# A change to a kernel

A Trainium2 kernel in Tile for eight cores. Each change is traced through the code before it is run; then its result is given, and at the end why.

## The inputs

From the reference program:

~~~python
kernel_name = 'mk_flamingo_gated_d1_seqx_r8_244991'
~~~

The reference program's inputs, by name, type and shape, before any split over the cores:

~~~text
x: bfloat16 [2, 512, 128]
ctx_768: bfloat16 [2, 154, 96]
g_xattn: bfloat16 [1]
g_ffn: bfloat16 [1]
L0_xattn_Wq: bfloat16 [128, 128]
L0_xattn_bq: bfloat16 [128]
L0_xattn_Wk: bfloat16 [96, 128]
L0_xattn_bk: bfloat16 [128]
L0_xattn_Wv: bfloat16 [96, 128]
L0_xattn_bv: bfloat16 [128]
L0_xattn_Wo: bfloat16 [128, 128]
L0_xattn_bo: bfloat16 [128]
L0_ffn_gate_w: bfloat16 [128, 8]
L0_ffn_w1: bfloat16 [8, 128, 512]
L0_ffn_b1: bfloat16 [8, 512]
L0_ffn_w2: bfloat16 [8, 512, 128]
L0_ffn_b2: bfloat16 [8, 128]
~~~

## The kernel

This version passes the check below.

~~~python
from concourse import mybir
BF = mybir.dt.bfloat16
F16 = mybir.dt.float16
F32 = mybir.dt.float32
AF = mybir.ActivationFunctionType
OP = mybir.AluOpType
AX = mybir.AxisListType
ET = mybir.EngineType
def input_shard_spec():
    return {
        "x": ("core_a", ("core_b", "hbm"), None),
        "ctx_768": ("core_a", None, None),
    }
def kernel(tc, ins, outs):
    nc = tc.nc
    out = outs[0]
    pe, dve, act, pool, sp = nc.tensor, nc.vector, nc.scalar, nc.gpsimd, nc.sync
    with tc.sbuf_pool(name="sb", bufs=1) as sb, tc.psum_pool(name="ps", bufs=1) as ps:
        def S(shape, dt, name):
            return sb.tile(shape, dt, name=name)
        def P(shape, dt, name, bank):
            return ps.tile(shape, dt, name=name, offset=bank * 2048)
        ident = S([128, 128], BF, "ident")
        onesb = S([128, 128], BF, "onesb")
        cmat = S([128, 128], BF, "cmat")
        x_s = S([128, 128], BF, "x_s")
        c_s = S([77, 192], BF, "c_s")
        wk = S([97, 128], BF, "wk")
        wv = S([97, 128], BF, "wv")
        wq = S([128, 128], BF, "wq")
        wo = S([128, 128], BF, "wo")
        bq = S([128, 1], BF, "bq")
        tie = S([128, 8], BF, "tie")
        bo = S([128, 1], BF, "bo")
        gw = S([128, 8], BF, "gw")
        g2 = S([128, 2], BF, "g2")
        w1 = S([128, 8, 512], BF, "w1")
        w2 = S([128, 8, 4, 128], BF, "w2")
        b1z = S([128, 512], BF, "b1z")
        b2z = S([128, 128], BF, "b2z")
        cT = S([97, 256], BF, "cT")
        Vm = S([128, 4, 160], F16, "Vm")
        Vr = S([128, 4, 32], F16, "Vr")
        OM = S([128, 160], F16, "OM")
        OR = S([128, 32], F16, "OR")
        ohP = S([128, 4, 32], F16, "ohP")
        mask = S([128, 4], F32, "mask")
        mr = S([128, 4], F32, "mr")
        mrd = S([128, 32], F32, "mrd")
        mh = S([128, 16], F32, "mh")
        okm = S([128, 2, 128], BF, "okm")
        ok = S([1, 1], F32, "ok")
        fl = S([1, 1], mybir.dt.int32, "fl")
        acc = S([128, 128], BF, "mine")
        w1_d = ins["L0_ffn_w1"].rearrange("e d h -> d e h")
        w2_d = ins["L0_ffn_w2"].rearrange("e (p c) d -> p e (c d)", c=4)
        Km = [S([128, 128], F16, f"Km{j}") for j in range(4)]
        Pm12 = S([128, 4, 256], BF, "Pm12")
        Pm = [S([128, 4, 128], BF, f"Pm{j}")[:] for j in (0, 3, 4)]
        Pm[1:1] = [Pm12[:, :, 0:128], Pm12[:, :, 128:256]]
        sc = float(8 ** -0.5)
        M = S([128, 264], F16, "M")
        KR = S([128, 16, 32], F16, "KR")
        with tc.manual_schedule(engines={ET.PE, ET.Activation, ET.DVE, ET.Pool, ET.SP}):
            act.preload_act_table_set("natural_log_exp_and_others")
            dve.memset(onesb[:], 1.0)
            sp.dma_start(out=x_s[:], in_=ins["x"][0, :, :])
            sp.dma_start(out=wq[:], in_=ins["L0_xattn_Wq"][:, :])
            sp.dma_start(out=c_s[:], in_=ins["ctx_768"][0, :, :].rearrange("(p t) d -> p (t d)", t=2))
            sp.dma_start(out=wk[0:96, :], in_=ins["L0_xattn_Wk"][:, :])
            sp.dma_start(out=wk[96:97, :], in_=ins["L0_xattn_bk"][:].unsqueeze(0))
            sp.dma_start(out=g2[:, 0:1], in_=ins["g_xattn"][:].unsqueeze(0).to_broadcast([128, 1]))
            sp.dma_start(out=g2[:, 1:2], in_=ins["g_ffn"][:].unsqueeze(0).to_broadcast([128, 1]))
            sp.dma_start(out=wv[0:96, :], in_=ins["L0_xattn_Wv"][:, :])
            sp.dma_start(out=bo[:], in_=ins["L0_xattn_bo"][:].unsqueeze(1))
            pool.affine_select(ident[:], onesb[:], pattern=[[-1, 128]], compare_op=OP.is_equal, fill=0.0, base=0, channel_multiplier=1)
            pool.dma_start(out=bq[:], in_=ins["L0_xattn_bq"][:].unsqueeze(1))
            pool.dma_start(out=wv[96:97, :], in_=ins["L0_xattn_bv"][:].unsqueeze(0))
            pool.memset(b1z[:], -1e30)
            pool.dma_start(out=wo[:], in_=ins["L0_xattn_Wo"][:, :])
            pool.dma_start(out=gw[:], in_=ins["L0_ffn_gate_w"][:, :])
            b1_d = ins["L0_ffn_b1"].rearrange("(i t) h -> t i h", t=2)
            for t in range(2):
                (sp, pool)[t].dma_start(out=b1z[t : t + 103 : 34, :], in_=b1_d[t, :, :])
            pool.memset(OR[:], 0.0)
            for g in range(4):
                pool.memset(OR[32 * g : 32 * g + 26, 8 * g : 8 * g + 8], 1.0)
            for e in range(8):
                pool.memset(tie[:, e : e + 1], -e * 2.0**-31)
            pool.memset(b2z[:], 0.0)
            pool.memset(ohP[:], 0.0)
            for i in range(2):
                e = slice(4 * i, 4 * i + 4)
                sp.dma_start(out=w1[:, e, :], in_=w1_d[:, e, :])
                sp.dma_start(out=w2[:, e, :, :].rearrange("p e c d -> p e (c d)"), in_=w2_d[:, e, :])
            dve.memset(cT[:], 0.0)
            dve.memset(cT[96:97, 0:128], 1.0)
            dve.memset(cT[96:97, 128:256].rearrange("p (g k) -> p g k", g=4)[:, :, 0:26], 1.0)
            dve.memset(Vm[:], 0.0)
            dve.memset(OM[:], 0.0)
            dve.memset(OM[:].rearrange("p (j f) -> p j f", f=40)[:, :, 0:8], 1.0)
            dve.tensor_reduce(mask[:], ident[:].rearrange("p (q j d) -> p j q d", q=4, j=4), AX.XY, OP.add)
            dve.tensor_reduce(mh[:], ident[:].rearrange("p (h d) -> p h d", h=16), AX.X, OP.add)
            dve.tensor_reduce(mr[:], ident[:].rearrange("p (r k) -> p r k", r=4), AX.X, OP.add)
            dve.tensor_copy(mrd[:].rearrange("p (r d) -> p r d", r=4), mr[:].unsqueeze(2).to_broadcast([128, 4, 8]))
            act.activation(cmat[:], ident[:], AF.Copy, bias=-1.0 / 128)
            act.activation(M[:, 0:128], ident[:], AF.Copy, bias=-1.0 / 128)
            act.activation(M[:, 136:264], ident[:], AF.Copy)
            def tokens(t):
                return t.rearrange("d (p i f) -> d i p f", p=16, i=2)
            def halves(t):
                return t.rearrange("d (i p f) -> d i p f", p=16, i=2)
            def dummy(k, t):
                for _ in range(k):
                    pe.matmul(t, lhsT=onesb[:], rhs=onesb[:])
            def dummy_cols(k, t):
                for _ in range(k):
                    for q in range(4):
                        pe.matmul(t[32 * q : 32 * q + 32, :], lhsT=onesb[:, 0:32], rhs=onesb[:], skip_group_check=True)
            p_R = P([128, 4, 128], F32, "p_R", 4)
            p_d = p_R[:, 0, :]
            dummy(16, p_d)
            p_xT = P([128, 128], BF, "p_xT", 0)
            pe.transpose(p_xT[:], x_s[:], ident[:])
            st1 = S([128, 6], F32, "st1")
            ag1 = S([128, 2], F32, "ag1")
            dve.bn_stats(st1[:], x_s[:])
            dve.bn_aggr(ag1[:], st1[:])
            xT = S([128, 128], BF, "xT")
            xTp = S([128, 128], BF, "xTp")
            act.activation(xT[:], p_xT[:], AF.Copy)
            p_cs = P([128, 128], F32, "p_cs", 3)
            dummy(2, p_d)
            pe.matmul(p_cs[:], lhsT=onesb[:], rhs=wq[:])
            ln1 = S([128, 1], F32, "ln1")
            rs1 = S([128, 1], F32, "rs1")
            act.activation(ln1[:], ag1[:, 1:2], AF.Ln, bias=1e-5)
            csm = S([128, 128], F32, "csm")
            dve.tensor_tensor(csm[:], p_cs[:], ag1[:, 0:1].to_broadcast([128, 128]), OP.mult)
            act.activation(rs1[:], ln1[:], AF.Exp, scale=-0.5)
            p_XW = P([128, 128], F32, "p_XW", 2)
            dummy(1, p_d)
            pe.matmul(p_XW[:], lhsT=xT[:], rhs=wq[:])
            p_cT = P([96, 160], BF, "p_cT", 1)
            pe.transpose(p_cT[:, 0:77], c_s[:, 0:96], ident[0:77, 0:77])
            pe.transpose(p_cT[:, 80:157], c_s[:, 96:192], ident[0:77, 0:77])
            XW = S([128, 128], F16, "XW")
            dve.tensor_tensor(XW[:], p_XW[:], csm[:], OP.subtract)
            dg1 = S([128, 128], F16, "dg1")
            dve.tensor_scalar(dg1[:], ident[:], rs1[:], None, OP.mult)
            dve.memset(KR[:, :, 26:32], 0.0)
            ga = S([128, 2], F32, "ga")
            gsn = S([128, 2], F32, "gsn")
            gt = S([128, 2], F32, "gt")
            ge = S([128, 2], F32, "ge")
            gd = S([128, 2], F32, "gd")
            gr = S([128, 2], F32, "gr")
            gn = S([128, 2], F32, "gn")
            cTv = p_cT[:].rearrange("p (t k) -> p t k", t=2)
            act.activation(cT[0:96, 0:128].rearrange("p (t k) -> p t k", t=2), cTv[:, :, 0:64], AF.Copy)
            act.activation(
                cT[0:96, 128:256].rearrange("p (g k) -> p g k", g=4)[:, :, 0:26].rearrange("p g (t k) -> p g t k", t=2),
                cTv[:, :, 64:77].unsqueeze(1).to_broadcast([96, 4, 2, 13]),
                AF.Copy,
            )
            act.activation(halves(xTp[:]), tokens(xT[:]), AF.Copy)
            p_Q = P([128, 128], F32, "p_Q", 5)
            p_K = P([128, 128], F32, "p_K", 7)
            p_V = P([128, 288], F32, "p_V", 6)
            dummy(5, p_d)
            pe.matmul(p_K[:], lhsT=wk[:], rhs=cT[:, 0:128], skip_group_check=True)
            pe.matmul(p_Q[:], lhsT=XW[:], rhs=dg1[:])
            pe.matmul(p_V[:, 256:288], lhsT=wk[:], rhs=cT[:, 128:160], skip_group_check=True)
            QT = S([128, 128], F16, "QT")
            act.activation(QT[:], p_Q[:], AF.Identity, bias=bq[:])
            def keys(j):
                dve.scalar_tensor_tensor(Km[j][:], p_K[:], 1.0, mask[:, j : j + 1].to_broadcast([128, 128]), OP.mult, OP.mult)
            keys(0)
            act.activation(ga[:], g2[:], AF.Abs)
            act.activation(ge[:], ga[:], AF.Exp, scale=-2.0)
            p_S = P([128, 4, 512], F32, "p_S", 0)
            def scores(*js):
                for j in js:
                    for q in range(4):
                        s = slice(32 * q, 32 * q + 32)
                        pe.matmul(p_S[:, q, 128 * j : 128 * j + 128], lhsT=Km[j][s, 0:128], rhs=QT[s, :])
            def exp(p, *js):
                out_p = Pm12[:] if js == (1, 2) else Pm[js[0]]
                act.activation(out_p, p, AF.Exp, scale=sc)
            def values(j, p_Z, p_O):
                kw = dict(stop=j == 3, skip_group_check=True)
                lo, hi = slice(0, 32), slice(32, 128)
                for k in range(3):
                    for q in range(4):
                        s = slice(32 * q, 32 * q + 32)
                        ones, v = (OM[:, 32 * j : 32 * j + 32], Vm[:, q, 32 * j : 32 * j + 32]) if j < 4 else (OR[:], Vr[:, q, :])
                        p = Pm[j][:, q, :]
                        if k == 0:
                            pe.matmul(p_Z[s, :], lhsT=ones, rhs=p[:, hi], start=j == 0, **kw)
                        elif k == 1:
                            pe.matmul(p_O[s, 0:128], lhsT=v, rhs=p, start=j == 0, **kw)
                        else:
                            pe.matmul(p_O[s, 128:160], lhsT=ones, rhs=p[:, lo], start=False, **kw)
            woT = S([128, 128], BF, "woT")
            WoM = S([128, 264], F16, "WoM")
            bog = S([128, 128], F16, "bog")
            Mlo = S([128, 8], BF, "Mlo")
            WoMlo = S([128, 8], BF, "WoMlo")
            dummy(3, p_d)
            scores(0)
            exp(p_S[:, :, 0:128], 0)
            dve.scalar_tensor_tensor(
                KR[:, :, 0:26],
                p_V[:, 256:282].unsqueeze(1).to_broadcast([128, 16, 26]),
                1.0,
                mh[:].unsqueeze(2).to_broadcast([128, 16, 26]),
                OP.mult,
                OP.mult,
            )
            for c in range(4):
                pe.matmul(p_R[:, c, :], lhsT=KR[:, 4 * c : 4 * c + 4, :], rhs=QT[:])
            p_d2 = p_Q[:]
            pe.matmul(p_V[:, 0:128], lhsT=cT[:, 0:128], rhs=wv[:], skip_group_check=True)
            pe.matmul(p_V[:, 128:256], lhsT=cT[:, 128:256], rhs=wv[:], skip_group_check=True)
            exp(p_R[:], 4)
            for j in (1, 2, 3):
                keys(j)
            dve.tensor_copy(
                Vm[:].rearrange("p q (j f) -> p q j f", f=40)[:, :, :, 0:8],
                p_V[:, 0:128].rearrange("p (q j d) -> p q j d", q=4, j=4),
            )
            dve.scalar_tensor_tensor(
                Vr[:],
                p_V[:, 128:256].rearrange("p (c f) -> p c f", c=4),
                1.0,
                mrd[:].unsqueeze(1).to_broadcast([128, 4, 32]),
                OP.mult,
                OP.mult,
            )
            dummy(1, p_d2)
            pe.matmul(p_d2, lhsT=onesb[0:32, :], rhs=onesb[0:32, :])
            scores(1, 2, 3)
            exp(p_S[:, :, 128:384], 1, 2)
            exp(p_S[:, :, 384:512], 3)
            p_oT = P([128, 136], F32, "p_oT", 7)
            pe.matmul(p_oT[:, 0:128], lhsT=wo[:], rhs=ident[:], skip_group_check=True)
            pe.matmul(p_oT[:, 128:136], lhsT=cmat[:], rhs=gw[:], skip_group_check=True)
            dve.tensor_scalar(gsn[:], g2[:], 0.0, 2.0, OP.is_ge, OP.mult)
            dve.tensor_scalar(gd[:], ge[:], 1.0, None, OP.add)
            dve.tensor_copy(woT[:], p_oT[:, 0:128])
            dve.tensor_scalar(M[:, 128:136], p_oT[:, 128:136], 0.5, None, OP.mult)
            dve.tensor_scalar(gn[:], ge[:], -1.0, 1.0, OP.mult, OP.add)
            dve.reciprocal(gr[:], gd[:])
            dve.scalar_tensor_tensor(Mlo[:], p_oT[:, 128:136], 0.5, M[:, 128:136], OP.mult, OP.subtract)
            dve.scalar_tensor_tensor(gn[:], gsn[:], -1.0, gn[:], OP.add, OP.mult)
            dve.tensor_tensor(gt[:], gn[:], gr[:], OP.mult)
            pool.tensor_tensor(bog[:], bo[:].to_broadcast([128, 128]), gt[:, 0:1].to_broadcast([128, 128]), OP.mult)
            pool.dma_start(out=b2z[0:8, :], in_=ins["L0_ffn_b2"][:, :])
            p_Z = P([128, 96], F32, "p_Z", 6)
            p_O = P([128, 160], F32, "p_O", 5)
            p_dw = P([128, 128], F32, "p_dw", 4)[:]
            values(0, p_Z, p_O)
            values(4, p_Z, p_O)
            p_wm = P([128, 264], F32, "p_wm", 7)
            pe.matmul(p_wm[:], lhsT=woT[:], rhs=M[:], start=True, stop=False, skip_group_check=True)
            pe.matmul(p_wm[:, 128:136], lhsT=woT[:], rhs=Mlo[:], start=False, stop=True, skip_group_check=True)
            dummy(4, p_dw)
            dve.tensor_scalar(WoM[:], p_wm[:], gt[:, 0:1], None, OP.mult)
            dve.scalar_tensor_tensor(WoMlo[:], p_wm[:, 128:136], gt[:, 0:1], WoM[:, 128:136], OP.mult, OP.subtract)
            values(1, p_Z, p_O)
            values(2, p_Z, p_O)
            values(3, p_Z, p_O)
            kw = dict(start=False, stop=False, skip_group_check=True)
            def prefix(n):
                p_L = P([128, 136], F32, "p_L" + n, 4)
                p_C = P([128, 128], F32, "p_C" + n, 7)
                p_CT = P([128, 128], F32, "p_CT" + n, 0)
                p_X = P([128, 256], F32, "p_X" + n, 6)
                pe.matmul(p_L[:, 0:8], lhsT=xTp[:], rhs=M[:, 128:136], start=True, stop=False, skip_group_check=True)
                pe.matmul(p_L[:, 0:8], lhsT=xTp[:], rhs=Mlo[:], **kw)
                pe.matmul(p_L[:, 0:8], lhsT=onesb[:], rhs=tie[:], **kw)
                pe.matmul(p_CT[:], lhsT=M[:, 0:128], rhs=xTp[:], start=True, stop=False)
                pe.matmul(p_C[:], lhsT=xTp[:], rhs=M[:, 0:128], start=True, stop=False, skip_group_check=True)
                pe.matmul(p_L[:, 0:8], lhsT=bog[:], rhs=M[:, 128:136], **kw)
                pe.matmul(p_L[:, 0:8], lhsT=bog[:], rhs=Mlo[:], **kw)
                pe.matmul(p_C[:], lhsT=bog[:], rhs=M[:, 0:128], **kw)
                pe.matmul(p_CT[:], lhsT=M[:, 0:128], rhs=bog[:], start=False, stop=False)
                pe.matmul(p_X[:, 0:128], lhsT=xTp[:], rhs=M[:, 136:264], start=True, stop=False, skip_group_check=True)
                pe.matmul(p_X[:, 0:128], lhsT=bog[:], rhs=M[:, 136:264], **kw)
                return p_L, p_C, p_CT, p_X
            def rest(n, oT, p_L, p_C, p_CT, p_X):
                main = n == ""
                p_h = [P([128, 4, 128], F32, f"p_h{i}{n}", i) for i in range(1, 4)]
                pe.matmul(p_C[:], lhsT=oT[:], rhs=WoM[:, 0:128], start=False, stop=True, skip_group_check=True)
                pe.matmul(p_L[:, 0:8], lhsT=oT[:], rhs=WoM[:, 128:136], **kw)
                pe.matmul(p_L[:, 0:8], lhsT=oT[:], rhs=WoMlo[:], start=False, stop=True, skip_group_check=True)
                pe.matmul(p_CT[:], lhsT=WoM[:, 0:128], rhs=oT[:], start=False, stop=True)
                pe.matmul(p_X[:, 0:128], lhsT=oT[:], rhs=WoM[:, 136:264], start=False, stop=True, skip_group_check=True)
                if main:
                    dummy(6, p_h[2][:, 0, :])
                sq = S([128, 128], F32, f"sq{n}")
                ssq = S([128, 1], F32, f"ssq{n}")
                ln2 = S([128, 1], F32, f"ln2{n}")
                rs2 = S([128, 1], F32, f"rs2{n}")
                rs2h = S([128, 1], F16, f"rs2h{n}")
                dmA = S([128, 128], BF, f"dmA{n}")
                xn = S([128, 128], F16, f"xn{n}")
                mx = S([128, 1], F32, f"mx{n}")
                mx2 = S([128, 2], F32, f"mx2{n}")
                mA = S([128, 2], F32, f"mA{n}")
                x1T = S([128, 128], F16, f"x1T{n}")
                ohT = S([128, 128], F16, f"ohT{n}")
                xnT = [S([128, 128], F16, f"xnT{t}{n}") for t in range(2)]
                act.activation(sq[:], p_C[:], AF.Square, accum_out=ssq[:])
                dve.tensor_reduce(mx[:], p_L[:, 0:8], AX.X, OP.max)
                dve.tensor_reduce(mx2[:], p_L[:, 0:8].rearrange("p (i t) -> p t i", t=2), AX.X, OP.max)
                dve.tensor_tensor(
                    ohP[:, :, 0:8],
                    p_L[:, 0:8].unsqueeze(1).to_broadcast([128, 4, 8]),
                    mx[:].unsqueeze(2).to_broadcast([128, 4, 8]),
                    OP.is_equal,
                )
                dve.scalar_tensor_tensor(dmA[:], mx2[:, 1:2].to_broadcast([128, 128]), mx2[:, 0:1], ident[:], OP.is_le, OP.mult)
                dve.tensor_tensor(mA[:], mx2[:], mx[:].to_broadcast([128, 2]), OP.is_equal)
                p_oh = p_X[:, 128:256]
                pe.matmul(p_oh, lhsT=ohP[:].rearrange("p g e -> p (g e)"), rhs=ident[:], skip_group_check=True)
                if main:
                    pool.tensor_scalar(okm[:, 0, :], rZ[:], 1e17, None, OP.is_le)
                    pool.tensor_scalar(okm[:, 1, :], rZ[:], 1e-17, None, OP.is_ge)
                    for t in range(2):
                        pe.matmul(p_L[:, 8:136], lhsT=onesb[:], rhs=okm[:, t, :], start=t == 0, stop=t == 1, skip_group_check=True)
                act.activation(ln2[:], ssq[:], AF.Ln, scale=1.0 / 128, bias=1e-5)
                act.activation(x1T[:], p_CT[:], AF.Copy)
                act.activation(rs2h[:], ln2[:], AF.Exp, scale=-0.5)
                p_h.insert(0, P([128, 4, 128], F32, f"p_h0{n}", 0))
                act.activation(ohT[:], p_oh, AF.Copy)
                act.preload_act_table_set("gelu_and_others")
                p_n = [P([128, 128], F32, f"p_n{t}{n}", (5, 7)[t]) for t in range(2)]
                for t, m in ((0, dmA), (1, ident)):
                    pe.matmul(p_n[t][:], lhsT=rs2h[:].to_broadcast([128, 128]), rhs=m[:])
                if main:
                    pe.matmul(p_h[0][:, 0, 0:32], lhsT=onesb[0:32, :], rhs=onesb[0:32, 0:32])
                dve.tensor_tensor(xnT[0][:], p_n[0][:], x1T[:], OP.mult)
                b1v = b1z[:].rearrange("p (m c) -> p m c", c=4)
                for c in range(4):
                    for i in range(4):
                        s = slice(32 * i, 32 * i + 8)
                        pe.matmul(p_h[i][:, c, :], lhsT=b1v[s, :, c], rhs=ohT[s, :], start=c == 0, stop=False, skip_group_check=True)
                if main:
                    pe.matmul(p_oh[:, 0:1], lhsT=ident[:], rhs=onesb[:, 0:1], skip_group_check=True)
                td = S([128, 8], F32, f"td{n}")
                tr = S([128, 8], F32, f"tr{n}")
                te = S([128, 8], F32, f"te{n}")
                ts = S([128, 1], F32, f"ts{n}")
                tw = S([128, 1], F32, f"tw{n}")
                sg = S([128, 1], F32, f"sg{n}")
                gAB = S([128, 2], F32, f"gAB{n}")
                x1r = S([128, 128], F32, f"x1r{n}")
                dve.tensor_tensor(xn[:], p_n[1][:], x1T[:], OP.mult)
                dve.tensor_tensor(xnT[1][:], xn[:], xnT[0][:], OP.subtract)
                dve.tensor_copy(x1r[:], p_X[:, 0:128])
                hx = S([128, 1], F32, f"hx{n}")
                th = S([128, 8], F32, f"th{n}")
                dve.tensor_copy(rs2[:], rs2h[:])
                dve.scalar_tensor_tensor(hx[:], mx[:], -1.0, rs2[:], OP.mult, OP.mult)
                if main:
                    dve.tensor_reduce(ok[:], p_L[0:1, 8:136], AX.X, OP.min)
                def router():
                    act.activation(th[:], p_L[:, 0:8], AF.Tanh, scale=rs2[:], bias=hx[:])
                    dve.tensor_scalar(td[:], th[:], -1.0, 1.0, OP.mult, OP.add)
                    dve.reciprocal(tr[:], td[:])
                    dve.scalar_tensor_tensor(te[:], th[:], 1.0, tr[:], OP.add, OP.mult)
                    dve.tensor_reduce(ts[:], te[:], AX.X, OP.add)
                    dve.reciprocal(tw[:], ts[:])
                    dve.tensor_tensor(sg[:], tw[:], gt[:, 1:2], OP.mult)
                    dve.tensor_scalar(gAB[:], mA[:], sg[:], None, OP.mult)
                p_B = P([128, 128], F32, f"p_B{n}", 7)
                base = S([128, 128], F32, f"base{n}")
                h = []
                for i, t in ((0, 0), (1, 0), (0, 1), (1, 1), (2, 0), (2, 1), (3, 0), (3, 1)):
                    w1v = w1[:, 2 * i + t, :].rearrange("p (m c) -> p m c", c=4)
                    for c in range(4):
                        pe.matmul(p_h[i][:, c, :], lhsT=w1v[:, :, c], rhs=xnT[t][:], start=False, stop=t == 1 and c == 3, skip_group_check=True)
                    if t == 0:
                        continue
                    hi = S([128, 4, 128], BF, f"h{i}{n}")
                    act.activation(hi[:], p_h[i][:], AF.Gelu)
                    h.append(hi)
                    if i == 0:
                        router()
                pe.matmul(p_B[:], lhsT=ohT[:], rhs=b2z[:], skip_group_check=True)
                dve.scalar_tensor_tensor(base[:], p_B[:], sg[:], x1r[:], OP.mult, OP.add)
                if main:
                    dve.tensor_scalar(fl[:], ok[:], 255.5, None, OP.is_lt)
                p_Y = [P([128, 128], F32, f"p_Y{t}{n}", (5, 6)[t]) for t in range(2)]
                for i, t in ((0, 0), (0, 1), (1, 0), (1, 1), (2, 0), (3, 0), (2, 1), (3, 1)):
                    for c in range(4):
                        pe.matmul(p_Y[t][:], lhsT=h[i][:, c, :], rhs=w2[:, 2 * i + t, c, :], start=i == 0 and c == 0, stop=i == 3 and c == 3)
                accA = S([128, 128], F32, f"accA{n}")
                dve.scalar_tensor_tensor(accA[:], p_Y[0][:], gAB[:, 0:1], base[:], OP.mult, OP.add)
                if main:
                    dve.scalar_tensor_tensor(acc[:], p_Y[1][:], gAB[:, 1:2], accA[:], OP.mult, OP.add)
                else:
                    dve.scalar_tensor_tensor(accA[:], p_Y[1][:], gAB[:, 1:2], accA[:], OP.mult, OP.add)
                    pool.tensor_copy(acc[:], accA[:])
            lim = 10000.0 / sc
            def guarded():
                ma = S([128, 4], F32, "ma")
                mb = S([128, 4], F32, "mb")
                sK = S([128, 512], F32, "sK")
                rK = S([128, 128], F32, "rK")
                mq = S([128, 4, 32], BF, "mq")
                p_Z = P([128, 96], F32, "p_Zg", 6)
                p_O = P([128, 160], F32, "p_Og", 5)
                oT = S([128, 128], F16, "oTg")
                act.preload_act_table_set("natural_log_exp_and_others")
                Zl = S([128, 128], F32, "Zl")
                Zr = S([128, 128], F32, "Zr")
                for q in range(4):
                    s = slice(32 * q, 32 * q + 32)
                    p_a = P([128, 512], F32, f"p_a{q}", 1)
                    p_b = P([128, 512], F32, f"p_b{q}", 2)
                    p_c = P([128, 384], F32, f"p_c{q}", 3)
                    for j in range(4):
                        c = slice(128 * j, 128 * j + 128)
                        pe.matmul(p_a[:, c], lhsT=Km[j][s, :], rhs=QT[s, :], skip_group_check=True)
                        pe.matmul(p_b[:, c], lhsT=QT[s, :], rhs=Km[j][s, :], skip_group_check=True)
                    kr = KR[:, 4 * q : 4 * q + 4, :]
                    pe.matmul(p_c[:, 0:128], lhsT=QT[:], rhs=kr, skip_group_check=True)
                    pe.matmul(p_c[:, 128:256], lhsT=kr, rhs=QT[:], skip_group_check=True)
                    dve.tensor_reduce(ma[:], p_b[:].rearrange("p (j k) -> p j k", j=4), AX.X, OP.max)
                    dve.tensor_reduce(mb[:], p_c[:, 0:128].rearrange("p (j k) -> p j k", j=4)[:, :, 0:26], AX.X, OP.max)
                    dve.tensor_scalar(sK[:], p_a[:], lim, -lim, OP.min, OP.max)
                    dve.tensor_scalar(rK[:], p_c[:, 128:256], lim, -lim, OP.min, OP.max)
                    dve.tensor_tensor(ma[:], ma[:], mb[:], OP.max)
                    dve.tensor_scalar(mq[:], ma[:].unsqueeze(2).to_broadcast([128, 4, 32]), lim, -lim, OP.min, OP.max)
                    for j in range(4):
                        pe.matmul(p_b[:, 128 * j : 128 * j + 128], lhsT=mq[:, j, 0:1].to_broadcast([128, 128]), rhs=ident[:], skip_group_check=True)
                    pe.matmul(p_c[:, 256:384], lhsT=mq[:].rearrange("p j k -> p (j k)"), rhs=ident[:], skip_group_check=True)
                    for a, m in ((sK[:], p_b[:]), (rK[:], p_c[:, 256:384])):
                        dve.tensor_tensor(a, a, m, OP.subtract)
                        dve.tensor_scalar(a, a, 100.0, None, OP.min)
                    for j in range(4):
                        act.activation(Pm[j][:, q, :], sK[:, 128 * j : 128 * j + 128], AF.Exp, scale=sc)
                    act.activation(Pm[4][:, q, :], rK[:], AF.Exp, scale=sc)
                for j in (0, 4, 1, 2, 3):
                    values(j, p_Z, p_O)
                act.activation(Zl[:, 0:32], p_O[:, 128:160], AF.Ln)
                act.activation(Zl[:, 32:128], p_Z[:], AF.Ln)
                act.activation(Zr[:], Zl[:], AF.Exp, scale=-1.0)
                dve.tensor_tensor(halves(oT[:]), tokens(p_O[:, 0:128]), tokens(Zr[:]), OP.mult)
                rest("g", oT, *prefix("g"))
            main = prefix("")
            p_d = P([128, 128], F32, "p_dd", 3)[:]
            lnZ = S([128, 96], F32, "lnZ")
            rZ = S([128, 128], F32, "rZ")
            oT = S([128, 128], F16, "oT")
            dve.reciprocal(rZ[:, 0:32], p_O[:, 128:160])
            act.activation(lnZ[:], p_Z[:], AF.Ln)
            act.activation(rZ[:, 32:128], lnZ[:], AF.Exp, scale=-1.0)
            for c in (slice(0, 4), slice(4, 16)):
                dve.tensor_tensor(halves(oT[:])[:, :, c, :], tokens(p_O[:, 0:128])[:, :, c, :], tokens(rZ[:])[:, :, c, :], OP.mult)
            rest("", oT, *main)
            flag = nc.values_load(fl[0:1, 0:1], engines=[ET.PE, ET.Activation, ET.DVE, ET.Pool], skip_runtime_bounds_check_because="only compared with zero")
            with tc.If(flag != 0, preferred_fallthrough_block=False):
                guarded()
        every = [S([128, 512], BF, f"every{i}") for i in range(2)]
        with tc.collective(replica_groups=[list(range(8))], shared_outs=[t[:] for t in every], sems=2) as cc:
            for i in range(2):
                cc.remote_dma_broadcast_einops(every[i][:], acc[64 * i : 64 * i + 64, :], remote_sem=cc.sems[i], repeat="R (p f) d -> S (R p) (f d)", sizes={"f": 4})
            for i in range(2):
                cc.wait_inc(cc.sems[i], 16, acquire=[every[i][:]])
        o = out[:, :, :].flatten().rearrange("(p i f) -> i p f", i=2, p=128)
        for i in range(2):
            nc.sync.dma_start(out=o[i], in_=every[i][:])
~~~

## The check

Each version is built for the chip and then run in the instruction-level simulator with its race detector on. The run must end, and the outputs must be finite and agree with the reference within bounds. A version can fail by a data race, a semaphore race, a deadlock, NaN or inf, wrong values, a read of memory that it has not written, or a refusal by the build. The simulator fills memory that was never written with NaN and refuses most reads of bytes that still belong to an earlier tile. Tile gives a tile its slot at its first write; tiles of one tag take their slots in the order in which the code first writes them, while other ready work may be reordered; a deadlock over slots is found when the kernel is built. The race detector takes semaphore waits and drains, with what follows from them, as order. Queue order serves between TensorE's matmuls and transposes, except in the row-tile case below; on another engine it does not order a compute instruction's write after an earlier compute instruction's read, whatever the distance. It also counts as data races, when nothing orders them, two engines on one PSUM bank and 32-partition quadrant, reads included; two matmuls from different row tiles of one tiling mode into one bank and quadrant; and two Pool instructions in which different Q7 cores both read or both write the same 16 partitions, the cores being counted from each operand's start partition. A wait on an engine's compute instruction covers its earlier compute instructions. Most reads of SBUF or PSUM bytes last written under another tensor's name are refused, padding included.

## Change 1, to the kernel above

~~~diff
--- before.py
+++ after.py
@@ -239,9 +239,8 @@
             )
             dummy(1, p_d2)
             pe.matmul(p_d2, lhsT=onesb[0:32, :], rhs=onesb[0:32, :])
-            scores(1, 2, 3)
+            scores(1, 2)
             exp(p_S[:, :, 128:384], 1, 2)
-            exp(p_S[:, :, 384:512], 3)
             p_oT = P([128, 136], F32, "p_oT", 7)
             pe.matmul(p_oT[:, 0:128], lhsT=wo[:], rhs=ident[:], skip_group_check=True)
             pe.matmul(p_oT[:, 128:136], lhsT=cmat[:], rhs=gw[:], skip_group_check=True)
@@ -258,13 +257,16 @@
             pool.dma_start(out=b2z[0:8, :], in_=ins["L0_ffn_b2"][:, :])
             p_Z = P([128, 96], F32, "p_Z", 6)
             p_O = P([128, 160], F32, "p_O", 5)
-            p_dw = P([128, 128], F32, "p_dw", 4)[:]
+            p_S3 = P([128, 4, 128], F32, "p_S3", 4)
             values(0, p_Z, p_O)
+            for q in range(4):
+                s = slice(32 * q, 32 * q + 32)
+                pe.matmul(p_S3[:, q, :], lhsT=Km[3][s, 0:128], rhs=QT[s, :])
+            exp(p_S3[:], 3)
             values(4, p_Z, p_O)
             p_wm = P([128, 264], F32, "p_wm", 7)
             pe.matmul(p_wm[:], lhsT=woT[:], rhs=M[:], start=True, stop=False, skip_group_check=True)
             pe.matmul(p_wm[:, 128:136], lhsT=woT[:], rhs=Mlo[:], start=False, stop=True, skip_group_check=True)
-            dummy(4, p_dw)
             dve.tensor_scalar(WoM[:], p_wm[:], gt[:, 0:1], None, OP.mult)
             dve.scalar_tensor_tensor(WoMlo[:], p_wm[:, 128:136], gt[:, 0:1], WoM[:, 128:136], OP.mult, OP.subtract)
             values(1, p_Z, p_O)
~~~

### Trace

1. The hunks, in diff order.
- `scores(1, 2, 3)` becomes `scores(1, 2)`. Columns 384:512 of `p_S` (banks 0 to 3) are no longer written.
- `exp(p_S[:, :, 384:512], 3)` goes. This was the ACT read of those columns and the write of `Pm[3]`.
- `p_dw` (bank 4, `[128, 128]` F32) gives way to `p_S3`, `[128, 4, 128]` F32 in bank 4.
- After `values(0, ...)` come four matmuls from `Km[3]` and `QT` into `p_S3[:, q, :]`, then `exp(p_S3[:], 3)`.
- `dummy(4, p_dw)` goes.

2. Removed columns of `p_S`. Does anything still read 384:512? The reads of `p_S` are `exp(p_S[:, :, 0:128], 0)` and `exp(p_S[:, :, 128:384], 1, 2)`. `scores(0)` writes 0:128 and `scores(1, 2)` writes 128:384 in each bank, so every byte read has been written.

3. Producer of `Pm[3]`. `exp` with `js == (3,)` selects `Pm[3]`. After the insertion at `Pm[1:1]`, the list is Pm0, the two halves of Pm12, Pm3, Pm4, so index 3 is the tile `Pm3`. Input `[128, 4, 128]` matches output `[128, 4, 128]`. Its first reader is `values(3, p_Z, p_O)`, which comes later in the code.

4. Size and slot of `p_S3`. 4 x 128 x 4 bytes = 2048 bytes, exactly bank 4. The earlier tenant is `p_R`, also bank 4, whose last reader is `exp(p_R[:], 4)`; that line precedes the new matmuls, so the release can be met. The next tenant is `p_L` in `prefix("")`, whose first write must follow `exp(p_S3[:], 3)`. Could this form a cycle? PE reaches the new matmuls after `values(0)`, which needs exp 0 and `Vm`. ACT runs exp 0, exp 4, exp 1-2, then exp 3, and none of the first three needs the new matmuls. No cycle appears.

5. Operands of the new matmuls. `Km[3][s, 0:128]` is written by `keys(3)` and `QT` by the `AF.Identity` activation, both earlier in the code. Both operands are F16, and both start at partition 32q. Each is legal: K = 32, M = 128, N = 128, output within one bank.

6. Row tiles, run by hand.
- q = 0: operands on partitions 0:32, row tile 0; output `p_S3[:, 0, :]`, bank 4 bytes 0 to 511, partitions 0 to 127.
- q = 1: partitions 32:64, row tile 32; output bank 4 bytes 512 to 1023, partitions 0 to 127.
- q = 2: partitions 64:96; bytes 1024 to 1535 of bank 4.
- q = 3: partitions 96:128; bytes 1536 to 2047 of bank 4.
All four have the same tile shape, 32 rows by 128 columns, so they share one tiling mode.

7. Does anything separate them? In the former place, `p_S[:, q, 128 * j : 128 * j + 128]` with `p_S` as `[128, 4, 512]` put q in bank q, since one q row is 512 x 4 = 2048 bytes. Row tile and bank moved together there. In `p_S3` the q row is only 512 bytes, so four row tiles land in one bank and in all four quadrants. The Trainium skill's PSUM page says different row tiles cannot access the same bank at the same time and that software must synchronise them; disjoint columns do not help, as collision goes by bank and quadrant.

8. Is there an order by a wait? The loop body is a single `pe.matmul`; no other engine reads between trips, and the only consumer, `exp(p_S3[:], 3)`, follows the fourth. A wait for `keys(3)` or for the release of `p_R` stands before q = 0 and puts nothing between q = 0 and q = 1. Queue order on TensorE does not serve across row tiles of one tiling mode in one bank and quadrant under the check. The pair q = 0, q = 1 is therefore unordered, on every schedule.

9. Contrast in `guarded()`: `p_a[:, c]` takes four matmuls from one row tile per trip of q, and the next trip's `p_a{q}` must wait for DVE's read in `dve.tensor_scalar(sK[:], p_a[:], ...)`. The bias loop in `rest` sends row tile i to `p_h[i]`, a bank each. Neither resembles the new loop.

10. Removed dummies. `dummy(4, p_dw)` wrote bank 4 with no reader, so its loss affects timing alone. Values would agree if the four products landed intact; each is a separate group on disjoint columns, and clearing bits leaves data in place.

11. Forecast: the build finds nothing to refuse in the printed lines, and no deadlock is expected. The first fault should be the detector's report of two matmuls from different row tiles into bank 4 at `p_S3`, a data race that does not depend on the schedule.

Verdict before the run: it fails with a data race (chance of passing: 4 in 100).

### Result

The version failed with a data race.

~~~text
concourse.bass_interp.WorkerRaceCondition: Worker process crashed during simulation: 1 (exit code 1), 2 (exit code 1), 3 (exit code 1), 4 (exit code 1), 5 (exit code 1), 6 (exit code 1), 7 (exit code 1), 8 (exit code 1)
Worker 1 raised bass_rust.PsumBankConflict: PSUM bank conflict (core 0): PE WRITE(p_S3_322) and the earlier PE WRITE(p_S3_322) both use PSUM bank 4, partitions 0-31, and nothing orders them: the earlier instruction is PE instruction #140 and engine PE is only synchronized with PE instructions through #94. PSUM collision: two Tensor Engine matmuls from different row tiles (stationary operands at SBUF partitions 0 and 32, tiling mode 32x128) write the same PSUM bank quadrant (partitions 0-127 and 0-127) without ordering. The PE array runs different row tiles of one tiling mode concurrently; on t [cut]
Prior Instruction I-335 :  PE Matmult wait:S[Activation_88]>=14 out=[dt.float32@p_S3_322_set:[[512, 128], [1, 128]]] in=[dt.float16@QT_263_set:[[128, 32], [1, 128]], dt.float16@Km3_135_set:[[128, 32], [1, 128]]] start_tensor_calc=True stop_tensor_calc=True tile_size=(32, 128) tile_position=(0, 0) ldweights=False  layer=timed_kernel
Current Instruction I-336 :  PE Matmult out=[dt.float32@p_S3_322_set+128:[[512, 128], [1, 128]]] in=[dt.float16@QT_263_set+4096:[[128, 32], [1, 128]], dt.float16@Km3_135_set+4096:[[128, 32], [1, 128]]] start_tensor_calc=True stop_tensor_calc=True tile_size=(32, 128) tile_position=(32, 0) ldweights=False  layer=timed_kernel
Prior Instruction Traceback:
File "kernel.py", line 264, in kernel
pe.matmul(p_S3[:, q, :], lhsT=Km[3][s, 0:128], rhs=QT[s, :])
Current Instruction Traceback:
File "kernel.py", 
~~~

## Trying a fix

Steps 6 to 8 name it: I-335 and I-336 are trips q = 0 and q = 1 into `p_S3`, bank 4, row tiles 0 and 32, with PE ordered only through #94 against #140. Keeping the delay, `scores(3)` restores one bank per row tile; no later printed loop repeats the slip.

~~~diff
--- before.py
+++ after.py
@@ -258,10 +258,7 @@
             p_Z = P([128, 96], F32, "p_Z", 6)
             p_O = P([128, 160], F32, "p_O", 5)
-            p_S3 = P([128, 4, 128], F32, "p_S3", 4)
             values(0, p_Z, p_O)
-            for q in range(4):
-                s = slice(32 * q, 32 * q + 32)
-                pe.matmul(p_S3[:, q, :], lhsT=Km[3][s, 0:128], rhs=QT[s, :])
-            exp(p_S3[:], 3)
+            scores(3)
+            exp(p_S[:, :, 384:512], 3)
             values(4, p_Z, p_O)
             p_wm = P([128, 264], F32, "p_wm", 7)
~~~

Row tile q again writes bank q alone, where earlier scores used the same row tile. The new meeting is `scores(3)` with the read of columns 128:384 in the same banks; Tile should make it wait for that read, as `scores(1, 2)` waits for the first `exp`. ACT needs nothing from `scores(3)` before then, so no cycle appears. Bank 4 passes from `p_R` to `p_L`, and no PSUM is added. A small risk lies in the altered releases. Chance of passing: 93 in 100.

The patched version passed the check.

The pass shows this race gone and nothing behind it caught by the check; the patched version was not run on a chip. It cures the fault: row tile q writes bank q again. The delay of `scores(3)` past `values(0, p_Z, p_O)` and the loss of the dummies stay. Given up is the bank 4 tile, which kept these products apart from the `exp` still reading banks 0 to 3. No other printed place needs mending.

## Why change 1 failed

The deciding rule is that different row tiles of one tiling mode may not use one bank and quadrant at once, and software must order them; the message and the Trainium skill's PSUM page both state it. Before the change, `scores` had a bank per row tile and needed no order. A chip would be harmed too: the PSUM page measured error 1004 at four or more fp32 columns per matmul, and these write 128.

The trace in hindsight. The forecast was right, and steps 6 to 8 decided it. The message bears out step 8. A deadlock over slots is found when the kernel is built, and the failing version got through the build into simulation, so step 4's finding of no cycle held. Step 10's claim that values would agree with intact products was not run for the failing version; the patched version's pass shows only that the delayed scores give agreeing values from `p_S`. The trace named no second fault, and the pass showed none.

To carry over. When the outputs of matmuls from different row tiles are placed anew in PSUM, recompute the bytes per slice and check that no two row tiles of one tiling mode write the same bank and 32-partition quadrant unless a wait or an explicit drain orders them. Disjoint columns of one bank do not separate them.
